# A change to a kernel

A Trainium2 kernel in Tile for eight cores. Each change is traced through the code before it is run; then its result is given, and at the end why.

## The inputs

From the reference program:

~~~python
kernel_name = 'mk_decoder_preln_d1_seqx_r4_d61a82'
~~~

The reference program's inputs, by name, type and shape, before any split over the cores:

~~~text
x: bfloat16 [8, 100, 256]
ctx_768: bfloat16 [8, 361, 192]
L0_attn_a_logit: bfloat16 [256]
L0_attn_W_dx: bfloat16 [272, 256]
L0_attn_b_dx: bfloat16 [256]
L0_attn_W_x: bfloat16 [272, 256]
L0_attn_b_x: bfloat16 [256]
L0_attn_W_gx: bfloat16 [256, 256]
L0_attn_b_gx: bfloat16 [256]
L0_attn_W_ga: bfloat16 [256, 256]
L0_attn_b_ga: bfloat16 [256]
L0_attn_W_o: bfloat16 [256, 256]
L0_attn_b_o: bfloat16 [256]
L0_xattn_Wq: bfloat16 [256, 256]
L0_xattn_bq: bfloat16 [256]
L0_xattn_Wk: bfloat16 [192, 256]
L0_xattn_bk: bfloat16 [256]
L0_xattn_Wv: bfloat16 [192, 256]
L0_xattn_bv: bfloat16 [256]
L0_xattn_Wo: bfloat16 [256, 256]
L0_xattn_bo: bfloat16 [256]
L0_ffn_Wg: bfloat16 [256, 8]
L0_ffn_bg: bfloat16 [8]
L0_ffn_W1: bfloat16 [8, 256, 1024]
L0_ffn_b1: bfloat16 [8, 1024]
L0_ffn_W2: bfloat16 [8, 1024, 256]
L0_ffn_b2: bfloat16 [8, 256]
~~~

## The kernel

This version passes the check below.

~~~python
import numpy as np
import ml_dtypes
import concourse.bass as bass
from concourse import mybir
AF = mybir.ActivationFunctionType
OP = mybir.AluOpType
AX = mybir.AxisListType
BF = mybir.dt.bfloat16
F32 = mybir.dt.float32
U32 = mybir.dt.uint32
T = 100
D = 256
KV = 361
DC = 192
ET = mybir.EngineType
H = 8
E = 8
F = 1024
CAP = 240
GROUPS = [list(range(8))]
def input_shard_spec():
    ax = ("core_a", "core_b", "hbm")
    return {"x": (ax, None, None), "ctx_768": (ax, None, None)}
def _consts():
    c = np.zeros((128, 456), np.float32)
    c[:, 0:128] = np.eye(128)
    for t in range(T):
        c[:t, 128 + t] = 1.0
    pos = np.arange(T)[:, None]
    div = np.exp(np.arange(0, 16, 2) * (-np.log(10000.0) / 16))
    pe = np.zeros((T, 16))
    pe[:, 0::2] = np.sin(pos * div)
    pe[:, 1::2] = np.cos(pos * div)
    c[0:16, 228:328] = pe.T / 100.0
    c[16:18, 228:328] = 1.0
    c[:, 328:456] = 1.0
    return c.astype(ml_dtypes.bfloat16)
def _rank_masks():
    m = np.zeros((8, 8, T), np.float32)
    for p in range(8):
        m[p, :p, :] = 1.0
    return m.astype(ml_dtypes.bfloat16)
def kernel(tc, ins, outs):
    nc = tc.nc
    out = outs[0]
    w = {k.replace("L0_", ""): v for k, v in ins.items()}
    cst_d = nc.inline_tensor(_consts(), name="cst_tab")
    msk_d = nc.inline_tensor(_rank_masks(), name="msk_tab")
    order = tc.manual_schedule(engines={ET.PE, ET.Activation, ET.DVE, ET.SP, ET.Pool})
    with tc.sbuf_pool(name="sb", bufs=1) as sb, tc.psum_pool(name="ps", bufs=1) as pp, order:
        def S(shape, dt=BF, name=None):
            return sb.tile(shape, dt, name=name)
        def P(bank, shape, dt=F32, name=None, off=0):
            return pp.tile(shape, dt, name=name, offset=bank * 2048 + off)
        def mm(o, l, r, start, stop, **kw):
            return nc.tensor.matmul(o, l, r, start=start, stop=stop, **kw)
        def col(v):
            return v[:].rearrange("(a p) -> p a", p=128)
        def row(v):
            return v[:].rearrange("(a n) -> a n", a=1)
        zt = S([128, 512], BF, "zt")
        nc.vector.memset(zt[:], 0.0)
        wxa = S([128, 256], BF, "wxa")
        nc.vector.memset(wxa[:], 0.0)
        wda = S([128, 256], BF, "wda")
        nc.vector.memset(wda[:], 0.0)
        brow = S([128, 776], BF, "brow")
        nc.vector.memset(brow[:], 0.0)
        vb1 = S([128, 128], BF, "vb1")
        nc.vector.memset(vb1[:], 0.0)
        b2 = S([128, D], BF, "b2")
        nc.vector.memset(b2[:], 0.0)
        eps = S([T, 1], F32, "eps")
        nc.vector.memset(eps[:], 1e-5)
        half = S([128, 1], F32, "half")
        nc.vector.memset(half[:], 0.5)
        nhalf = S([128, 1], F32, "nhalf")
        nc.vector.memset(nhalf[:], -0.5)
        quart = S([128, 1], F32, "quart")
        nc.vector.memset(quart[:], 0.25)
        x_sb = S([T, D], BF, "x_sb")
        nc.sync.dma_start(out=x_sb[:], in_=w["x"][0])
        al = S([128, 2], BF, "al")
        nc.scalar.dma_start(out=al[:], in_=col(w["attn_a_logit"]))
        cst = S([128, 456], BF, "cst")
        nc.scalar.dma_start(out=cst[:], in_=cst_d[:])
        ident = cst[:, 0:128]
        strict = cst[:T, 128:228]
        pet = cst[:, 228:328]
        ones = cst[:, 328:456]
        def load2(eng, name, rows, cols, p=128):
            t = S([p, rows // p, cols], BF, name + "_sb")
            eng.dma_start(out=t[:], in_=w[name][0:rows, :].rearrange("(a p) c -> p a c", p=p))
            return t
        W1 = [S([128, 2, F], BF, f"W1_{e}") for e in range(E)]
        W2 = [S([128, 8, D], BF, f"W2_{e}") for e in range(E)]
        paced = []
        def wload(o, i):
            d = nc.sync.dma_start(out=o, in_=i)
            if len(paced) >= 5:
                tc.add_manual_dep(d.ins, paced[-5].ins.name,
                                  mybir.DependencyInfo(mybir.DependencyClass.Sync, mybir.DependencyReason.DATA),
                                  reason="keep the DMA queues short")
            paced.append(d)
        def load_w1(e):
            for q in range(2):
                wload(W1[e][:, :, q * 512:(q + 1) * 512],
                      w["ffn_W1"][e][:, q * 512:(q + 1) * 512].rearrange("(a p) f -> p a f", p=128))
        def load_w2(e):
            for q in range(2):
                wload(W2[e][:, q * 4:(q + 1) * 4, :],
                      w["ffn_W2"][e][q * 512:(q + 1) * 512, :].rearrange("(a p) d -> p a d", p=128))
        Wx = load2(nc.sync, "attn_W_x", 256, 256)
        Wgx = load2(nc.sync, "attn_W_gx", 256, 256)
        Wga = load2(nc.sync, "attn_W_ga", 256, 256)
        nc.sync.dma_start(out=brow[0:1, 0:256], in_=row(w["attn_b_gx"]))
        nc.sync.dma_start(out=brow[0:1, 256:512], in_=row(w["attn_b_ga"]))
        Wk = load2(nc.sync, "xattn_Wk", 192, 256, 96)
        Wq = load2(nc.sync, "xattn_Wq", 256, 256)
        ctx = S([128, 3, DC], BF, "ctx")
        nc.sync.dma_start(out=ctx[:, 0:2, :], in_=w["ctx_768"][0, 0:256, :].rearrange("(a p) c -> p a c", p=128))
        nc.sync.dma_start(out=ctx[:105, 2, :], in_=w["ctx_768"][0, 256:361, :])
        Wdx = load2(nc.sync, "attn_W_dx", 256, 256)
        Wo_r = load2(nc.sync, "attn_W_o", 256, 256)
        load_w1(0)
        nc.sync.dma_start(out=vb1[0:64, :], in_=w["ffn_b1"][:, :].rearrange("e (a p) -> (e a) p", p=128))
        Wv = load2(nc.sync, "xattn_Wv", 192, 256, 96)
        Wg = load2(nc.sync, "ffn_Wg", 256, E)
        Wo = load2(nc.sync, "xattn_Wo", 256, 256)
        load_w2(0)
        nc.sync.dma_start(out=b2[0:E, :], in_=w["ffn_b2"][:, :])
        for e in range(1, E - 2):
            load_w1(e)
            load_w2(e)
        load_w1(E - 2)
        load_w1(E - 1)
        load_w2(E - 2)
        load_w2(E - 1)
        nc.gpsimd.dma_start(out=wxa[0:16, :], in_=w["attn_W_x"][256:272, :])
        nc.gpsimd.dma_start(out=wxa[16:17, :], in_=row(w["attn_b_x"]))
        wps = [P(7, [128, 512], F32, "warm_ps")]
        def warm(n, cols=512):
            for _ in range(n):
                mm(wps[-1][:, :cols], zt[:, :128], zt[:, :cols], True, True)
        def stats(src, nm):
            st = S([T, 6], F32, nm + "_st")
            nc.vector.bn_stats(st[:], src)
            mv = S([T, 2], F32, nm + "_mv")
            nc.vector.bn_aggr(mv[:], st[:])
            return mv
        def rstd_act(mv, nm):
            lv = S([T, 1], F32, nm + "_lv")
            nc.scalar.activation(lv[:], mv[:, 1:2], AF.Sqrt, bias=eps[:])
            rs = S([T, 1], F32, nm + "_rs")
            nc.vector.reciprocal(rs[:], lv[:])
            return rs
        def apply(src, mv, rs, nm):
            o = S([T, D], BF, nm)
            nc.vector.tensor_scalar(o[:], src, mv[:, 0:1], rs[:], OP.subtract, OP.mult)
            return o
        def transpose2(src, bank, nm):
            tp = P(bank, [128, 2, T], BF, nm + "_tp")
            for j in range(2):
                nc.tensor.transpose(tp[:, j, :], src[:, j * 128:(j + 1) * 128], ident[:T, :T])
            dst = S([128, 2, T], BF, nm + "_T")
            nc.vector.tensor_copy(dst[:], tp[:])
            return dst
        warm(8)
        mv1 = stats(x_sb[:], "ln1")
        rs1 = S([T, 1], F32, "ln1_rs")
        lv1 = S([T, 1], F32, "lv1")
        nc.gpsimd.tensor_scalar(lv1[:], mv1[:, 1:2], 1e-5, None, OP.add)
        nc.gpsimd.tensor_tensor(rs1[:], lv1[:], nhalf[:T, :], OP.pow)
        tha = S([128, 2], F32, "tha")
        nc.scalar.activation(tha[:], al[:], AF.Tanh, scale=0.5)
        aexph = S([128, 2], F32, "aexph")
        nc.vector.tensor_scalar(aexph[:], tha[:], 0.25, 0.25, OP.mult, OP.add)
        xn1 = apply(x_sb[:], mv1, rs1, "xn1")
        sx2 = S([128, 2], F32, "sx2")
        nc.vector.scalar_tensor_tensor(sx2[:], aexph[:], -4.0, aexph[:], OP.mult, OP.mult)
        nc.vector.tensor_scalar(sx2[:], sx2[:], 1.0, 0.0, OP.add, OP.max)
        sxh = S([128, 2], F32, "sxh")
        nc.gpsimd.tensor_tensor(sxh[:], sx2[:], half[:].to_broadcast([128, 2]), OP.pow)
        nc.gpsimd.dma_start(out=wda[0:16, :], in_=w["attn_W_dx"][256:272, :])
        nc.gpsimd.dma_start(out=wda[16:17, :], in_=row(w["attn_b_dx"]))
        nc.gpsimd.dma_start(out=wda[17:18, :], in_=row(w["attn_b_o"]))
        bqT = S([128, 2], BF, "bqT")
        nc.gpsimd.dma_start(out=bqT[:], in_=col(w["xattn_bq"]))
        bvT = S([128, 2], BF, "bvT")
        nc.gpsimd.dma_start(out=bvT[:], in_=col(w["xattn_bv"]))
        nc.gpsimd.dma_start(out=brow[0:1, 512:768], in_=row(w["xattn_bo"]))
        nc.gpsimd.dma_start(out=brow[0:1, 768:776], in_=row(w["ffn_bg"]))
        msk = S([128, T], BF, "msk")
        nc.gpsimd.memset(msk[:], 0.0)
        call = S([128, 16], BF, "call")
        nc.gpsimd.memset(call[:], 0.0)
        gsb = S([T, 128], BF, "gsb")
        nc.gpsimd.memset(gsb[:], 0.0)
        pid = nc.gpsimd.partition_id()
        spid = nc.sync.partition_id()
        nc.gpsimd.dma_start(out=msk[0:8, :], in_=msk_d[bass.ds(pid, 1), :, :].rearrange("a r t -> (a r) t"))
        identf = S([128, 128], F32, "identf")
        nc.gpsimd.tensor_copy(identf[:], ident)
        xT1 = transpose2(xn1, 1, "x1")
        xhp = P(2, [128, 2, T], F32, "xhp")
        for j in range(2):
            cs = slice(j * 128, (j + 1) * 128)
            mm(xhp[:, j, :], wxa[:, cs], pet, True, False)
            mm(xhp[:, j, :], Wx[:, 0, cs], xT1[:, 0, :], False, False)
            mm(xhp[:, j, :], Wx[:, 1, cs], xT1[:, 1, :], False, True)
        wkTp = P(6, [128, 2, DC], BF, "wkTp")
        for a in range(2):
            for b in range(2):
                nc.tensor.transpose(wkTp[:, b, a * 96:(a + 1) * 96], Wk[:, a, b * 128:(b + 1) * 128], ident[:96, :96])
        wkT = S([128, 2, DC], BF, "wkT")
        xh = S([128, 2, T], BF, "xh")
        nc.vector.tensor_tensor(xh[:], xhp[:], sxh[:].unsqueeze(2).to_broadcast([128, 2, T]), OP.mult)
        nc.vector.tensor_copy(wkT[:], wkTp[:])
        gp = P(3, [128, 4, T], F32, "gp")
        for g, Wt in enumerate((Wgx, Wga)):
            for j in range(2):
                o = gp[:, g * 2 + j, :]
                mm(o, brow[:, g * 256 + j * 128:g * 256 + (j + 1) * 128], ones[:, :T], True, False)
                mm(o, Wt[:, 0, j * 128:(j + 1) * 128], xh[:, 0, :], False, False)
                mm(o, Wt[:, 1, j * 128:(j + 1) * 128], xh[:, 1, :], False, True)
        wqTp = P(5, [128, 2, 256], BF, "wqTp")
        for a in range(2):
            for b in range(2):
                nc.tensor.transpose(wqTp[:, b, a * 128:(a + 1) * 128], Wq[:, a, b * 128:(b + 1) * 128], ident)
        wqT = S([128, 2, 256], BF, "wqT")
        nc.vector.tensor_copy(wqT[:], wqTp[:])
        Ap = P(0, [96, 2, 256], F32, "Ap")
        for a in range(2):
            for j in range(2):
                mm(Ap[:, a, :], wkT[:, j, a * 96:(a + 1) * 96], wqT[:, j, :], j == 0, j == 1)
        sc = float(1.0 / np.sqrt(32.0))
        Ahi = S([96, 2, 256], BF, "Ahi")
        Alo = S([96, 2, 256], BF, "Alo")
        th = S([128, 4, T], F32, "th")
        nc.scalar.activation(th[:], gp[:], AF.Tanh, scale=0.5)
        ag = S([128, 2, T], F32, "ag")
        nc.vector.scalar_tensor_tensor(ag[:], th[:, 2:4, :], 1.0, aexph[:].unsqueeze(2).to_broadcast([128, 2, T]), OP.add, OP.mult)
        a2 = S([128, 2, T], F32, "a2")
        nc.vector.tensor_tensor(a2[:], ag[:], ag[:], OP.mult)
        om = S([128, 2, T], F32, "om")
        nc.scalar.activation(om[:], a2[:], AF.Sqrt, bias=quart[:], scale=-0.25)
        xg = S([128, 2, T], F32, "xg")
        nc.vector.scalar_tensor_tensor(xg[:], th[:, 0:2, :], 1.0, xh[:], OP.add, OP.mult)
        nc.vector.tensor_scalar(Ahi[:], Ap[:], sc, None, OP.mult)
        rows = [128, 128, 105]
        cTp = P(6, [96, 2, 384], BF, "cTp")
        for a in range(2):
            for t in range(3):
                n = rows[t]
                nc.tensor.transpose(cTp[:, a, t * 128:t * 128 + n], ctx[:n, t, a * 96:(a + 1) * 96], ident[:n, :n])
        cT = S([96, 2, KV], BF, "cT")
        ap_ = P(4, [T, D], F32, "attn_ps")
        mm(ap_[:], xT1[:, 0, :], Wdx[:, 0, :], True, False)
        mm(ap_[:], xT1[:, 1, :], Wdx[:, 1, :], False, False)
        nc.vector.tensor_tensor(xg[:], om[:], xg[:], OP.mult)
        nc.scalar.copy(cT[:], cTp[:, :, 0:KV])
        wps.append(P(1, [128, 512], F32, "warm1"))
        warm(3)
        hs = S([128, 2, T], BF, "hs")
        for j in range(2):
            nc.vector.tensor_tensor_scan(hs[:, j, :], ag[:, j, :], xg[:, j, :], 0.0, OP.mult, OP.add)
        Mhi = S([128, 2, KV], BF, "Mhi")
        Mlo = S([128, 2, KV], BF, "Mlo")
        mps = [P(5 + j, [128, KV], F32, f"mp{j}") for j in range(2)]
        def m_part(A, first, last):
            for j in range(2):
                for a in range(2):
                    mm(mps[j][:], A[:, a, j * 128:(j + 1) * 128], cT[:, a, :], first and a == 0, last and a == 1)
        m_part(Ahi, True, False)
        nc.vector.scalar_tensor_tensor(Alo[:], Ap[:], sc, Ahi[:], OP.mult, OP.subtract)
        mm(ap_[:], pet, wda[:], False, False)
        mm(ap_[:], hs[:, 0, :], Wo_r[:, 0, :], False, False)
        mm(ap_[:], hs[:, 1, :], Wo_r[:, 1, :], False, True)
        up = P(2, [96, 2], F32, "up")
        for a in range(2):
            for j in range(2):
                mm(up[:, a:a + 1], wkT[:, j, a * 96:(a + 1) * 96], bqT[:, j:j + 1], j == 0, j == 1)
        u = S([96, 2], BF, "u")
        nc.scalar.mul(u[:], up[:], sc)
        m_part(Alo, False, True)
        wvTp = P(2, [128, 2, DC], BF, "wvTp")
        for a in range(2):
            for b in range(2):
                nc.tensor.transpose(wvTp[:, b, a * 96:(a + 1) * 96], Wv[:, a, b * 128:(b + 1) * 128], ident[:96, :96])
        sp = P(3, [T, KV], F32, "sp")
        for a in range(2):
            mm(sp[:], u[:, a:a + 1].to_broadcast([96, T]), cT[:, a, :], a == 0, False)
        b1p = P(0, [128, 128], BF, "b1p")
        nc.tensor.transpose(b1p[:], vb1[:], ident)
        rp = P(7, [128, 2, 8], F32, "rp")
        mm(rp[:, 0, :], ones, Wg[:, 0, :], True, False)
        mm(rp[:, 0, :], ones, Wg[:, 1, :], False, True)
        mm(rp[:T, 1, :], ones[:, :T], brow[:, 768:776], True, True)
        warm(2)
        x1 = S([T, D], F32, "x1")
        nc.vector.scalar_tensor_tensor(x1[:], ap_[:], 0.5, x_sb[:], OP.mult, OP.add)
        nc.scalar.copy(Mhi[:, 0, :], mps[0][:])
        nc.scalar.copy(Mhi[:, 1, :], mps[1][:])
        mv2 = stats(x1[:], "ln2")
        def mlo(j):
            nc.vector.tensor_tensor(Mlo[:, j, :], mps[j][:], Mhi[:, j, :], OP.subtract)
        lv2 = S([T, 1], F32, "lv2")
        nc.scalar.activation(lv2[:], mv2[:, 1:2], AF.Sqrt, bias=eps[:])
        wvT = S([128, 2, DC], BF, "wvT")
        nc.scalar.copy(wvT[:], wvTp[:])
        mlo(0)
        rs2 = S([T, 1], F32, "rs2")
        nc.vector.reciprocal(rs2[:], lv2[:])
        xn2 = apply(x1[:], mv2, rs2, "xn2")
        mlo(1)
        xT2 = transpose2(xn2, 1, "x2")
        Bp = P(2, [96, 2, 256], F32, "Bp")
        for a in range(2):
            for j in range(2):
                mm(Bp[:, a, :], wvT[:, j, a * 96:(a + 1) * 96], Wo[:, j, :], j == 0, j == 1)
        Bm = S([96, 2, 256], BF, "Bm")
        nc.vector.tensor_copy(Bm[:], Bp[:])
        for m in (Mhi, Mlo):
            for j in range(2):
                mm(sp[:], xT2[:, j, :], m[:, j, :], False, m is Mlo and j == 1)
        bop = P(4, [T, D], F32, "bop")
        mm(bop[:], ones[:, :T], brow[:, 512:768], True, False)
        for j in range(2):
            mm(bop[:], bvT[:, j:j + 1].to_broadcast([128, T]), Wo[:, j, :], False, j == 1)
        VW = S([128, 3, D], BF, "VW")
        vps = [P(5, [128, 2, D], F32, "vp01"), P(6, [128, D], F32, "vp2")]
        for t in range(3):
            n = rows[t]
            o = vps[0][:n, t, :] if t < 2 else vps[1][:n, :]
            for a in range(2):
                mm(o, cT[:, a, t * 128:t * 128 + n], Bm[:, a, :], a == 0, a == 1)
        wps.append(P(7, [128, 512], F32, "warm2"))
        warm(2)
        nmax = S([T, 1], F32, "nmax")
        nc.vector.tensor_reduce(nmax[:], sp[:], AX.X, OP.max, negate=True)
        pr = S([T, KV], BF, "pr")
        ssum = S([T, 1], F32, "ssum")
        nc.scalar.activation(pr[:], sp[:], AF.Exp, bias=nmax[:], accum_out=ssum[:])
        x1b = S([T, D], F32, "x1b")
        nc.vector.tensor_tensor(x1b[:], bop[:], x1[:], OP.add)
        nc.scalar.copy(VW[:, 0:2, :], vps[0][:])
        nc.scalar.copy(VW[:105, 2, :], vps[1][:105, :])
        b1 = S([128, 64], F32, "b1")
        nc.vector.tensor_copy(b1[:], b1p[:, 0:64])
        Wgc = S([128, 2, E], F32, "Wgc")
        nc.vector.scalar_tensor_tensor(Wgc[:], rp[:, 0:1, :].to_broadcast([128, 2, E]), -1.0 / D, Wg[:], OP.mult, OP.add)
        bgb = S([T, E], F32, "bgb")
        nc.vector.tensor_copy(bgb[:], rp[:T, 1, :])
        rsum = S([T, 1], F32, "rsum")
        nc.vector.reciprocal(rsum[:], ssum[:])
        pTp = P(1, [128, 3, T], BF, "pTp")
        pT = S([128, 3, T], BF, "pT")
        for t in range(3):
            n = rows[t]
            nc.tensor.transpose(pTp[:n, t, :], pr[:, t * 128:t * 128 + n], ident[:T, :T])
        nc.vector.tensor_copy(pT[:, 0:2, :], pTp[:, 0:2, :])
        nc.vector.tensor_copy(pT[:105, 2, :], pTp[:105, 2, :])
        warm(2)
        op_ = P(0, [T, D], F32, "xo_ps")
        for t in range(3):
            n = rows[t]
            mm(op_[:], pT[:n, t, :], VW[:n, t, :], t == 0, t == 2)
        warm(2)
        x2 = S([T, D], F32, "x2")
        nc.vector.scalar_tensor_tensor(x2[:], op_[:], rsum[:], x1b[:], OP.mult, OP.add)
        mv3 = stats(x2[:], "ln3")
        x2tp = P(3, [128, 2, T], F32, "x2tp")
        for j in range(2):
            nc.tensor.transpose(x2tp[:, j, :], x2[:, j * 128:(j + 1) * 128], identf[:T, :T])
        wps.append(P(7, [128, 512], F32, "warm3"))
        warm(4)
        rs3 = rstd_act(mv3, "ln3")
        x2T = S([128, 2, T], F32, "x2T")
        nc.scalar.copy(x2T[:], x2tp[:])
        xn3 = apply(x2[:], mv3, rs3, "xn3")
        xT3 = transpose2(xn3, 1, "x3")
        lp = P(0, [T, E], F32, "lp")
        for j in range(2):
            mm(lp[:], x2T[:, j, :], Wgc[:, j, :], j == 0, j == 1)
        lg = S([T, E], F32, "lg")
        nc.vector.scalar_tensor_tensor(lg[:], lp[:], rs3[:], bgb[:], OP.mult, OP.add)
        top = S([T, 8], F32, "top")
        nc.vector.max(top[:], lg[:])
        oh = S([T, 2, E], BF, "oh")
        for k in range(2):
            nc.vector.tensor_scalar(oh[:, k, :], lg[:], top[:, k:k + 1], None, OP.is_equal)
        ohf = oh[:].rearrange("t k e -> t (k e)")
        dl = S([T, 1], F32, "dl")
        nc.vector.tensor_tensor(dl[:], top[:, 0:1], top[:, 1:2], OP.subtract)
        hps, hhs = {}, {}
        def w1(e):
            hps[e] = [P(4 + 2 * (e % 2) + b, [128, 4, T], F32, f"hp{e}_{b}") for b in range(2)]
            for f in range(8):
                o = hps[e][f // 4][:, f % 4, :]
                for j in range(2):
                    mm(o, W1[e][:, j, f * 128:(f + 1) * 128], xT3[:, j, :], j == 0, j == 1)
        def gelu(e):
            hh = S([128, 8, T], BF, f"h{e}")
            hhs[e] = hh
            z = S([128, 4, T], F32, f"z{e}")
            nc.vector.tensor_tensor(z[:], hps[e][1][:], b1[:, e * 8 + 4:e * 8 + 8].unsqueeze(2).to_broadcast([128, 4, T]), OP.add)
            for f in range(4):
                nc.scalar.activation(hh[:, f, :], hps[e][0][:, f, :], AF.Gelu_apprx_tanh, bias=b1[:, e * 8 + f:e * 8 + f + 1])
            nc.scalar.activation(hh[:, 4:8, :], z[:], AF.Gelu_apprx_tanh)
        yps = {}
        def w2t(e):
            if e % 2 == 0:
                yps[e // 2] = P(1 + e // 2, [128, 2, 2, T], F32, f"yp{e}")
            for j in range(2):
                for f in range(8):
                    mm(yps[e // 2][:, e % 2, j, :], W2[e][:, f, j * 128:(j + 1) * 128], hhs[e][:, f, :], f == 0, f == 7)
        def w2n(e, y, lo, hi):
            for f in range(lo, hi):
                mm(y[:], hhs[e][:, f, :], W2[e][:, f, :], f == 0, f == 7)
        w1(0)
        gelu(0)
        cp = P(0, [128, 16], F32, "cp")
        mm(cp[:], ones[:T, :], ohf, True, True)
        cmine = S([1, 16], BF, "cmine")
        nc.vector.tensor_copy(cmine[:], cp[0:1, :])
        with tc.collective(replica_groups=GROUPS, shared_outs=[call[:]], sems=1) as cc:
            (recv,) = cc.sems
            inc = cc.remote_dma_broadcast_einops(call[0:8, :], cmine[:], remote_sem=recv, repeat="R p f -> S (R p) f")
            cc.wait_inc(recv, inc, acquire=[call[:]])
        w1(1)
        gelu(1)
        thg = S([T, 1], F32, "thg")
        nc.scalar.activation(thg[:], dl[:], AF.Tanh, scale=0.5)
        gv = S([T, 2], F32, "gv")
        nc.vector.tensor_scalar(gv[:, 0:1], thg[:], 0.5, 0.5, OP.mult, OP.add)
        nc.vector.tensor_scalar(gv[:, 1:2], thg[:], -0.5, 0.5, OP.mult, OP.add)
        ohg = S([T, 2, E], F32, "ohg")
        nc.vector.tensor_tensor(ohg[:], oh[:], gv[:].unsqueeze(2).to_broadcast([T, 2, E]), OP.mult)
        w2t(0)
        w1(2)
        gelu(2)
        w2t(1)
        w1(3)
        gelu(3)
        pos = P(0, [T, 2, E], F32, "pos")
        posf = pos[:].rearrange("t k e -> t (k e)")
        mm(posf, strict, ohf, True, False)
        mm(posf, msk[:], call[:], False, False)
        mm(pos[:, 1, :], ones[:, :T], call[:, 0:8], False, True)
        gk = S([T, 2, E], F32, "gk")
        nc.vector.scalar_tensor_tensor(gk[:], pos[:], float(CAP) - 0.5, ohg[:], OP.is_lt, OP.mult)
        gs = S([T, E], F32, "gs")
        nc.vector.tensor_tensor(gs[:], gk[:, 0, :], gk[:, 1, :], OP.add)
        nc.vector.tensor_copy(gsb[:, 0:E], gs[:])
        w2t(2)
        gB = S([128, E, T], F32, "gB")
        gbps = []
        def gate_copy(i):
            gbp, lo, hi = gbps[i]
            nc.vector.tensor_copy(gB[:, lo:hi, :], gbp[:, 0:hi - lo, :])
        def gate_rows(bank, lo, hi):
            gbp = P(bank, [128, 4, T], F32, f"gbp{lo}")
            for e in range(lo, hi):
                mm(gbp[:, e - lo, :], gsb[:, e:e + 1].to_broadcast([T, 128]), ident[:T, :T], True, True)
            gbps.append((gbp, lo, hi))
        accT = S([128, 2, T], F32, "accT")
        def yacc(q):
            t = S([128, 2, 2, T], F32, f"yt{q}")
            g = gB[:, 2 * q:2 * q + 2, :].unsqueeze(2).to_broadcast([128, 2, 2, T])
            nc.vector.tensor_tensor(t[:], yps[q][:], g, OP.mult)
            nc.gpsimd.tensor_tensor(accT[:], t[:, 0, :, :] if q == 0 else accT[:], t[:, 1 if q == 0 else 0, :, :], OP.add)
            if q:
                nc.gpsimd.tensor_tensor(accT[:], accT[:], t[:, 1, :, :], OP.add)
        gate_rows(0, 0, 4)
        gate_rows(3, 4, 6)
        gTp = gbps[1][0][:, 2, :]
        mm(gTp, gsb[:], ident[:T, :T], True, True)
        gT = S([128, T], BF, "gT")
        w1(4)
        gate_copy(0)
        gate_copy(1)
        nc.vector.tensor_copy(gT[:], gTp)
        gelu(4)
        yacc(0)
        w2t(3)
        w1(5)
        gelu(5)
        yacc(1)
        w2t(4)
        w1(6)
        gelu(6)
        acc = S([T, D], F32, "acc")
        bp = P(0, [T, D], F32, "bp")
        mm(bp[:], gT[:], b2[:], True, True)
        nc.vector.tensor_tensor(acc[:], bp[:], x2[:], OP.add)
        w2t(5)
        yacc(2)
        w1(7)
        gelu(7)
        y6 = P(1, [T, D], F32, "y6")
        w2n(6, y6, 0, 8)
        acc6 = S([T, D], F32, "acc6")
        nc.vector.scalar_tensor_tensor(acc6[:], y6[:], gs[:, 6:7], acc[:], OP.mult, OP.add)
        y7 = P(2, [T, D], F32, "y7")
        w2n(7, y7, 0, 4)
        acp = P(0, [T, 2, 128], F32, "acp")
        for j in range(2):
            nc.tensor.transpose(acp[:, j, :], accT[:, j, :], identf[:])
        w2n(7, y7, 4, 8)
        accb = S([T, D], F32, "accb")
        nc.vector.tensor_tensor(accb[:], acp[:].rearrange("t a c -> t (a c)"), acc6[:], OP.add)
        fin = S([T, D], BF, "fin")
        nc.vector.scalar_tensor_tensor(fin[:], y7[:], gs[:, 7:8], accb[:], OP.mult, OP.add)
        every = S([T, 8, D], BF, "every")
        with tc.collective(replica_groups=GROUPS, shared_outs=[every[:]], sems=1) as cc:
            (recv,) = cc.sems
            inc = cc.remote_dma_broadcast_einops(every[:], fin[:], remote_sem=recv, repeat="R p f -> S p R f")
            cc.wait_inc(recv, inc, acquire=[every[:]])
        with tc.If(spid == 0):
            nc.sync.dma_start(out=out[:, :, :].rearrange("b t d -> t b d"), in_=every[:])
~~~

## The check

Each version is built for the chip and then run in the instruction-level simulator with its race detector on. The run must end, and the outputs must be finite and agree with the reference within bounds. A version can fail by a data race, a semaphore race, a deadlock, NaN or inf, wrong values, a read of memory that it has not written, or a refusal by the build. The simulator fills memory that was never written with NaN and refuses most reads of bytes that still belong to an earlier tile. Tile gives a tile its slot at its first write; tiles of one tag take their slots in the order in which the code first writes them, while other ready work may be reordered; a deadlock over slots is found when the kernel is built. The race detector takes semaphore waits and drains, with what follows from them, as order. Queue order serves between TensorE's matmuls and transposes, except in the row-tile case below; on another engine it does not order a compute instruction's write after an earlier compute instruction's read, whatever the distance. It also counts as data races, when nothing orders them, two engines on one PSUM bank and 32-partition quadrant, reads included; two matmuls from different row tiles of one tiling mode into one bank and quadrant; and two Pool instructions in which different Q7 cores both read or both write the same 16 partitions, the cores being counted from each operand's start partition. A wait on an engine's compute instruction covers its earlier compute instructions. Most reads of SBUF or PSUM bytes last written under another tensor's name are refused, padding included.

## Change 1, to the kernel above

~~~diff
--- before.py
+++ after.py
@@ -334,25 +334,15 @@
             o = vps[0][:n, t, :] if t < 2 else vps[1][:n, :]
             for a in range(2):
                 mm(o, cT[:, a, t * 128:t * 128 + n], Bm[:, a, :], a == 0, a == 1)
-        wps.append(P(7, [128, 512], F32, "warm2"))
-        warm(2)
+        wps.append(P(2, [128, 512], F32, "warm2"))
+        warm(1, 256)
         nmax = S([T, 1], F32, "nmax")
         nc.vector.tensor_reduce(nmax[:], sp[:], AX.X, OP.max, negate=True)
         pr = S([T, KV], BF, "pr")
         ssum = S([T, 1], F32, "ssum")
         nc.scalar.activation(pr[:], sp[:], AF.Exp, bias=nmax[:], accum_out=ssum[:])
-        x1b = S([T, D], F32, "x1b")
-        nc.vector.tensor_tensor(x1b[:], bop[:], x1[:], OP.add)
-        nc.scalar.copy(VW[:, 0:2, :], vps[0][:])
+        nc.vector.tensor_copy(VW[:, 0:2, :], vps[0][:])
         nc.scalar.copy(VW[:105, 2, :], vps[1][:105, :])
-        b1 = S([128, 64], F32, "b1")
-        nc.vector.tensor_copy(b1[:], b1p[:, 0:64])
-        Wgc = S([128, 2, E], F32, "Wgc")
-        nc.vector.scalar_tensor_tensor(Wgc[:], rp[:, 0:1, :].to_broadcast([128, 2, E]), -1.0 / D, Wg[:], OP.mult, OP.add)
-        bgb = S([T, E], F32, "bgb")
-        nc.vector.tensor_copy(bgb[:], rp[:T, 1, :])
-        rsum = S([T, 1], F32, "rsum")
-        nc.vector.reciprocal(rsum[:], ssum[:])
         pTp = P(1, [128, 3, T], BF, "pTp")
         pT = S([128, 3, T], BF, "pT")
         for t in range(3):
@@ -360,7 +350,11 @@
             nc.tensor.transpose(pTp[:n, t, :], pr[:, t * 128:t * 128 + n], ident[:T, :T])
         nc.vector.tensor_copy(pT[:, 0:2, :], pTp[:, 0:2, :])
         nc.vector.tensor_copy(pT[:105, 2, :], pTp[:105, 2, :])
-        warm(2)
+        rsum = S([T, 1], F32, "rsum")
+        nc.vector.reciprocal(rsum[:], ssum[:])
+        x1b = S([T, D], F32, "x1b")
+        nc.vector.tensor_tensor(x1b[:], bop[:], x1[:], OP.add)
+        warm(1, 256)
         op_ = P(0, [T, D], F32, "xo_ps")
         for t in range(3):
             n = rows[t]
@@ -369,6 +363,12 @@
         x2 = S([T, D], F32, "x2")
         nc.vector.scalar_tensor_tensor(x2[:], op_[:], rsum[:], x1b[:], OP.mult, OP.add)
         mv3 = stats(x2[:], "ln3")
+        b1 = S([128, 64], F32, "b1")
+        nc.vector.tensor_copy(b1[:], b1p[:, 0:64])
+        Wgc = S([128, 2, E], F32, "Wgc")
+        nc.vector.scalar_tensor_tensor(Wgc[:], rp[:, 0:1, :].to_broadcast([128, 2, E]), -1.0 / D, Wg[:], OP.mult, OP.add)
+        bgb = S([T, E], F32, "bgb")
+        nc.vector.tensor_copy(bgb[:], rp[:T, 1, :])
         x2tp = P(3, [128, 2, T], F32, "x2tp")
         for j in range(2):
             nc.tensor.transpose(x2tp[:, j, :], x2[:, j * 128:(j + 1) * 128], identf[:T, :T])
~~~

### Trace

1. Hunks, in order.
 - Hunk 1a: `warm2` moves from bank 7 to bank 2, and its two 512-column matmuls become one of 256 columns.
 - Hunk 1b: `VW[:, 0:2, :]` is copied by VectorE instead of ScalarE (source bank 5). The `x1b` add (bank 4), the `b1` copy (bank 0), `Wgc` and `bgb` (bank 7), and `rsum` leave this place.
 - Hunk 2: `rsum` and `x1b` reappear after the `pT` copies, and the warm matmul before `op_` shrinks to one of 256 columns on `warm2`.
 - Hunk 3: `b1`, `Wgc` and `bgb` reappear after `mv3 = stats(x2[:], "ln3")`, so after `op_` and `x2`.

2. Bank 2 for `warm2`. The earlier tile there is `Bp`, last read by `nc.vector.tensor_copy(Bm[:], Bp[:])`. The `vps` matmuls read `Bm` and are written before the warm matmul, so that copy precedes it. `warm2` is used up to the warm call after the `op_` matmuls. The next bank 2 tile is `yps[1]`, first written in `w2t(2)`. Both writers are TensorE, in queue order. Closed.

3. VectorE copy of `vps[0]`. It is legal: VectorE reads PSUM and writes bf16 to SBUF. Shapes are `[128, 2, 256]` on both sides. ScalarE meanwhile reads `vps[1]` in bank 6, a different bank, and writes `VW[:105, 2, :]`, which is disjoint from columns 0:2. The `op_` matmuls read both results through tracked dependencies. Closed.

4. `rsum` and `x1b`. `rsum` reads `ssum` from the Exp; `x1b` reads `bop` in bank 4. Both are written before `x2` reads them, on the same engine with tracked dependencies. Bank 4 is next taken by `hps[0]` in `w1(0)`, long after `x1b`. Closed.

5. How does Tile treat a new tile over bytes whose old tile has a reader later in the code? The version before the change shows it. There `warm2 = P(7, ...)` was written by `warm(2)` while `Wgc` and `bgb` read `rp`, also in bank 7, further down. It passed, so the warm matmul's slot must have waited for those later readers. No cycle arose: ahead of `bgb` on VectorE stood only `nmax`, `x1b`, `b1` and `Wgc`, none needing TensorE work after the warm matmul. In the changed code `rp` is read by `Wgc` and `bgb` before `warm3`, the next bank 7 tile, is written. No trouble for `rp`.

6. Same question for bank 0 and `b1p`.
 - `b1p = P(0, [128, 128], BF, "b1p")` occupies bytes 0 to 255 of bank 0 in each partition, written by the transpose of `vb1`.
 - Its only reader is `nc.vector.tensor_copy(b1[:], b1p[:, 0:64])`, now after `mv3`.
 - `op_ = P(0, [T, D], F32, "xo_ps")` covers bytes 0 to 1023 of the same bank on partitions 0 to 99.
 The two overlap. Previously the `b1` copy stood before `op_` was written; now it stands after.

7. Following the waits.
 - The first `op_` matmul (`t == 0`) takes the slot and so needs `b1p` released. Release depends on all accessors, hence on the `b1` copy.
 - The `b1` copy is a VectorE instruction written after `nc.vector.scalar_tensor_tensor(x2[:], op_[:], rsum[:], x1b[:], ...)` and the two `stats` instructions on `x2`.
 - `x2` reads `op_`, so it needs the third `op_` matmul (`t == 2`).
 - Could the scheduler lift the `b1` copy above `x2`? `order = tc.manual_schedule(engines={ET.PE, ET.Activation, ET.DVE, ET.SP, ET.Pool})` names VectorE and TensorE, so their queues keep the written order.
 The circle is `op_` matmul, `b1` copy, `x2`, `op_` matmul. It does not depend on timing.

8. Could it instead be a stale read, with `op_` written at once and `b1` then reading its bytes? Step 5 argues against it: under that rule the earlier `rp` reads after `warm2` would have been refused. The wait on release is what fits the passing code.

9. Remaining: `x2tp` in bank 3 follows `sp`, last read by `nmax` and Exp, both before the `pTp` transposes that need `pr`. `pTp` in bank 1 follows the `xn2` transpose tile, copied out before the `sp` matmuls that use `xT2`. `b1` is first used in `gelu(0)`, later than its new place. Closed.

10. Forecast: one fault, met on every schedule. Bank 0 cannot pass from `b1p` to `op_` until a VectorE copy that sits behind the consumer of `op_`. A slot deadlock, most likely reported at build time, is expected; a refused stale read of `b1p` is the less likely form.

Verdict before the run: it deadlocks (chance of passing: 3 in 100).

### Result

The version deadlocked.

~~~text
concourse.bass_interp.DeadlockException: Deadlock detected!
Tile xo_ps_441 (needed by I-442, InstMatmult from kernel.py::56) is waiting for a slot of tag 'offset=0 bytes=2048 bufs=1 align_bytes=32' of pool 'ps' (bufs=1); all of that tag's slots are held by b1p_365.
If the tiles on a line above must be live at the same time, raise bufs= for their tag or give some of them another tag.
If tiles on the same bytes must be live at the same time, give one of them other bytes, for example with offset= or a larger ring window.
Core 0, ins I-443, InstMatmult from kernel.py::56 deadlocked waiting for instruction I-442, InstMatmult from kernel.py::56 to start in instruction I-443
Core 0, ins I-444, InstMatmult from kernel.py::56 deadlocked waiting for instruction I-443, InstMatmult from kernel.py::56 to start in instruction I-444
Core 0, ins I-448, InstTensorScalarPtr from kernel.py::364 deadlocked waiting for instruction I-444, InstMatmult from kernel.py::56 to complete in instruction I-448
Core 0, ins I-450, InstBNStats from kernel.py::147 deadlocked waiting for instruction I-448, InstTensorScalarPtr from kernel.py::364 to complete in instruction I-450
Core 0, ins I-452, InstBNStatsAggregate from kernel.py::149 deadlocked waiting for instruction I-450, InstBNStats from kernel.py::147 to complete in instruction I-452
Core 0, ins I-454, InstTensorCopy from kernel.py::367 deadlocked waiting for instruction I-452, InstBNStatsAggregate from kernel.py::149 to start in instruction I-454
Core 0, ins I-456, InstTensorScalarPtr from kernel.py::369 deadlocked waiting for instruction I-454, InstTensorCopy from kernel.py::367 to start in instruction I-456
Core 0, ins I-458, InstTensorCopy from kernel.py::371 deadlocked waiting for instruction I-456, InstTensorS
~~~

## Trying a fix

Steps 6 and 7 found it: xo_ps_441, needed by I-442, waits for b1p_365, whose reader I-454 sits behind I-448, which needs I-444. The repair here queues the `b1` copy before `x2`; beside `x1b`, the deferral past the `pT` copies survives.

~~~diff
--- before.py
+++ after.py
@@ -355,4 +355,6 @@
         x1b = S([T, D], F32, "x1b")
         nc.vector.tensor_tensor(x1b[:], bop[:], x1[:], OP.add)
+        b1 = S([128, 64], F32, "b1")
+        nc.vector.tensor_copy(b1[:], b1p[:, 0:64])
         warm(1, 256)
         op_ = P(0, [T, D], F32, "xo_ps")
@@ -364,6 +366,4 @@
         nc.vector.scalar_tensor_tensor(x2[:], op_[:], rsum[:], x1b[:], OP.mult, OP.add)
         mv3 = stats(x2[:], "ln3")
-        b1 = S([128, 64], F32, "b1")
-        nc.vector.tensor_copy(b1[:], b1p[:, 0:64])
         Wgc = S([128, 2, E], F32, "Wgc")
         nc.vector.scalar_tensor_tensor(Wgc[:], rp[:, 0:1, :].to_broadcast([128, 2, E]), -1.0 / D, Wg[:], OP.mult, OP.add)
~~~

The `b1` copy then waits only for the early transpose into `b1p` and for VectorE work that needs nothing from `op_`, so bank 0 is released. `Wgc` and `bgb` may stay late: they read `rp` in bank 7, and `warm3` follows without feeding them. No tile or byte is added. The remaining risk is a fault hidden by the deadlock, such as around `warm2` in bank 2, which looks ordered behind `Bm`. Chance of passing: 94 in 100.

The patched version passed the check.

The run confirms that queueing the `b1` copy ahead of `x2` cures the fault, and that no second fault stood behind it for the check; the patched version was not run on a chip. It gives up one part of the change, the place of `b1` after `mv3`; `Wgc` and `bgb` keep theirs. Any place for the copy ahead of `x2` on VectorE would break the same circle. No hunk was tested alone.

## Why change 1 failed

The message shows the deciding rule at work: a tile waits while an earlier tile of its one-slot tag is held. The holder is released only after its last reader. `tc.manual_schedule(...)` names PE and DVE, so that reader keeps its written place. Before the change, the `b1` copy stood ahead of the `op_` matmuls and of `x2`, so nothing that it waited for needed `op_`.

On a chip. The build stops while the instructions are being ordered, so no program exists and nothing reaches a chip.

The trace in hindsight. Step 7 decided it, and the slot rule that step 5 inferred from the passing kernel is confirmed.

Step 5's phrase "none needing TensorE work after the warm matmul" holds: in the passing kernel `nmax` reads `sp` and `x1b` reads `bop`, both written by TensorE before `warm2`. Its sentence "In the changed code `rp` is read by `Wgc` and `bgb` before `warm3`" holds too, and the patched version passes with both reads left in that late place.

The result settles step 8's doubt: the build waits for the slot and deadlocks, and no stale read of `b1p` is reported. Step 10's placing of the failure at build time is settled as well.

To carry over. When a change moves the last read of a PSUM tile later on a manually ordered engine, find the next tile on the same one-slot bank and check that the moved read does not wait, directly or through other work, for anything that needs that next tile.
